# A change to a kernel

A Trainium2 kernel in raw Bass. Each change is traced through the code before it is run; then its result is given, and at the end why.

## The inputs

From the reference program:

~~~python
kernel_name = 'mk_macaron_d2_jaxref_r8_5f0de3'
~~~

The reference program's inputs, by name, type and shape:

~~~text
L0_attn_tokens: float32 [4, 512, 128]
L0_attn_norm_w: float32 [128]
L0_attn_Wq: float32 [128, 1024]
L0_attn_Wkv: float32 [128, 2048]
L0_attn_Wout: float32 [1024, 128]
L0_attn_Wg: float32 [128, 16]
L0_ffn_W1: float32 [512, 128]
L0_ffn_b1: float32 [512]
L0_ffn_W2: float32 [128, 512]
L0_ffn_b2: float32 [128]
L1_attn_ln_gamma: float32 [128]
L1_attn_ln_beta: float32 [128]
L1_attn_w_qkv: float32 [3072, 128]
L1_attn_w_out: float32 [128, 1024]
L1_attn_b_out: float32 [128]
L1_ffn_Wg: float32 [128, 8]
L1_ffn_bg: float32 [8]
L1_ffn_W1: float32 [8, 128, 512]
L1_ffn_W2: float32 [8, 512, 128]
L1_ffn_W3: float32 [8, 128, 512]
~~~

## The kernel

This version passes the check below. Parts that the changes do not touch are left out, as marked.

~~~python
import math
from contextlib import ExitStack
import concourse.bass as bass
from concourse import mybir
from concourse.bass import ds
F32 = mybir.dt.float32
F16 = mybir.dt.float16
BF16 = mybir.dt.bfloat16
I32 = mybir.dt.int32
U32 = mybir.dt.uint32
ALU = mybir.AluOpType
ACT = mybir.ActivationFunctionType
AX = mybir.AxisListType
PHASES = ("ffn", "attn0", "ffn", "moe", "attn1", "moe")
def macaron_block(nc: bass.Bass, ins, out, phases):
    tokens = ins["L0_attn_tokens"]
    NB, SEQ, D = tokens.shape
    P = 128
    TOK = NB * SEQ
    NT = TOK // P
    TPB = SEQ // P
    CH = 512
    NCH = TOK // CH
    TPC = CH // P
    INNER = ins["L0_attn_Wq"].shape[1]
    HEADS = ins["L0_attn_Wg"].shape[1]
    DH = INNER // HEADS
    PAIRS = HEADS // 2
    ITEMS = NB * PAIRS
    DFF = ins["L0_ffn_W1"].shape[0]
    FB = DFF // P
    EXPERTS, _, H = ins["L1_ffn_W1"].shape
    HB = H // P
    TOPK = 2
    PARTS = 2
    HNT = NT // PARTS
    HCH = NCH // PARTS
    HT = (TOPK * TOK // PARTS + EXPERTS * (P - 1)) // P
    ETILES = PARTS * HT
    W_UP = 64.0
# ... lines 41 to 47 left out
    with ctx:
# ... lines 49 to 52 left out
        X = sb("X", [P, NT, D], F32)
# ... lines 54 to 65 left out
        before = sb("before", [P, P], F16)
# ... lines 67 to 104 left out
        top8 = sb("top8", [P, NT, 8], F32)
        idx8 = sb("idx8", [P, NT, 8], U32)
        iota_e = sb("iota_e", [P, HNT, EXPERTS], F32)
        upto = sb("upto", [P, EXPERTS, EXPERTS], F32)
# ... lines 109 to 119 left out
        def carve(shape, dt):
            size = math.prod(shape)
            words = size if dt in (F32, I32, U32) else size // 2
            at = used[0]
            used[0] += words
            assert used[0] <= ARENA, used[0]
            v = arena[:, at:at + words]
            if dt != F32:
                v = v.bitcast(dt)
            names = "abcdef"[:len(shape)]
            if len(shape) > 1:
                v = v.rearrange(f"p ({' '.join(names)}) -> p {' '.join(names)}",
                                **{c: s for c, s in zip(names, shape)})
            return v
# ... lines 134 to 144 left out
        VH = carve([RING, TPB, 2, DH + 2], F16)
        VL = carve([RING, TPB, 2, DH], F16)
# ... lines 147 to 152 left out
        MX = carve([TPB, 2, DH], F16)
        O32 = carve([TPB, 2, DH], F32)
# ... lines 155 to 157 left out
        osc = carve([2, 2, TPB], F32)
        masked = carve([2, CH], BF16)
        MX_DONE = (0, 2, 6, 8)
        TRI_AT = (0, DH - 2, 2 * (DH - 2))
        TRI_W = (DH - 2, DH - 2, P - 2 * (DH - 2))
        BIG = 60000.0
        used[0] = 18224
        Yt = carve([NCH, TOPK, TPC, D], F32)
        used[0] = 18224
        in_row = carve([TOPK * HNT, P], F16)
        in_tile = carve([TOPK * HNT, 4, HT], F16)
        rank_sb = carve([HNT + 1, EXPERTS], F32)
# ... lines 170 to 172 left out
        at_i = carve([2, TOPK, HNT], I32)
        at_h = carve([2, TOPK, HNT], F16)
        wh_r = carve([2, TOPK, HNT], F16)
        tile_h = carve([TOPK, HNT], F16)
        idxf = carve([TOPK, HNT], F32)
        hot = carve([TOPK, HNT, EXPERTS], F32)
        hoth = carve([HNT, EXPERTS], F16)
        prod = carve([TOPK, HNT, EXPERTS], F32)
        first = carve([TOPK, HNT], F32)
        wts = carve([4, HNT], F32)
        posf = carve([TOPK, HNT], F32)
        posi = carve([TOPK, HNT], I32)
# ... lines 185 to 190 stand in the diff
        used[0] = ARENA - 1024
        YS = carve([YRING, D], F32)
        tile_ei = carve([64], I32)
        row_i = carve([2, ETILES], I32)
        wup = carve([ETILES], F32)
        used[0] = walk_at
        XG = carve([XRING, D], F32)
        XTt = carve([2, 2, P], F16)
        SA = carve([2, H], F32)
        GL = carve([GRING, HB, P], F16)
# ... lines 201 to 206 stand in the diff
        s_x_in = [sem("x_in0"), sem("x_in1"), sem("x_in2"), sem("x_in3")]
        s_small_in = sem("small_in")
        s_b1_in = sem("b1_in")
        s_b1_set = sem("b1_set")
        s_f_in = sem("f_in")
# ... lines 212 to 216 left out
        s_dve_step = sem("dve_step")
# ... lines 218 to 243 left out
        s_x_half = sem("x_half")
        s_x_moe = sem("x_moe")
# ... lines 246 to 256 left out
        s_v_lo = sem("v_lo")
# ... lines 258 to 280 left out
        s_r_exp = sem("r_exp")
        s_r_hot = sem("r_hot")
# ... lines 283 to 288 left out
        s_r_got = sem("r_got")
# ... lines 290 to 307 left out
        s_y_got = [sem("y_got0"), sem("y_got1"), sem("y_got2"), sem("y_got3")]
# ... lines 309 to 312 left out
            def step(ins):
                n[0] += 1
                ins.then_inc(chain, 1)
                eng.wait_ge(chain, n[0])
# ... lines 317 to 346 left out
        RANK_BANK, SUM_BANK, WEIGHT_BANK = (0, 6), (3, 7), (2, 6)
# ... lines 348 to 399 left out
        LAGS = (0, 1, 2, 3, 4)
        TURNS = ITEMS + LAGS[-1]
# ... lines 402 to 412 left out
        KEY_AT = {k: UNIT_AT[u] + at for u, unit in enumerate(EXP_UNITS) for k, at in unit}
# ... lines 414 to 421 left out
        def second_weights(i):
            bank = ps[:, 6 + i % 2, :]
# ... lines 424 to 431 left out
        def _(sp):
# ... lines 433 to 441 left out
            for c in range(1, NCH):
                sp.dma_start(X[:, TPC * c:TPC * (c + 1), :], x_in[:, TPC * c:TPC * (c + 1), :]).then_inc(s_x_in[c], 16)
# ... lines 444 to 465 left out
            def moe(n, m):
                for c in range(NCH):
                    sp.wait_ge(s_ln_xn, NORM_NO[n, c])
                    at = c % HCH * CH
                    sp.dma_start(x_rows[c // HCH][at:at + CH].rearrange("(p t) d -> p t d", t=TPC),
                                 XN[:, TPC * c:TPC * (c + 1), :]).then_inc(s_x_rows[c // HCH], 16)
                for h in range(PARTS):
                    for k in range(YRING):
                        sp.wait_ge(s_y_out[k], moved(m, k, HT * (h + 1)))
                    for c in range(HCH * h, HCH * (h + 1)):
                        for j in range(TOPK):
                            at = j * TOK + c * CH
                            sp.dma_start(Yt[:, c, j],
                                         y_rows[at:at + CH].rearrange("(p t) d -> p t d", t=TPC)
                                         ).then_inc(s_y_got[c], 16)
# ... lines 481 to 483 left out
            def stored(h):
                for c in range(HCH * h, HCH * (h + 1)):
                    sp.wait_ge(s_x_moe, TOPK * (NCH + c + 1))
                    sp.dma_start(x_out[:, TPC * c:TPC * (c + 1), :], X[:, TPC * c:TPC * (c + 1), :]
# ... lines 488 to 492 left out
        def _(pool):
# ... lines 494 to 496 left out
            step(g.affine_select(out=ident[:], in_=ones32[:], pattern=[[-1, P]], compare_op=ALU.is_equal, fill=0.0,
# ... lines 498 to 505 left out
            def rstd_of(n, c):
                pool.wait_ge(s_ln_mv, NORM_NO[n, c])
                t4 = slice(TPC * c, TPC * (c + 1))
                mean, var = mv[:, t4, 0], mv[:, t4, 1]
                twice = {1: RMS_EPS, 4: LN_EPS}.get(n)
                g.tensor_scalar(pw[:, 1, t4], mean, -1.0, None, ALU.mult)
                if twice is None:
                    step(g.tensor_scalar(pw[:, 0, t4], var, LN_EPS, None, ALU.add))
                else:
                    step(g.tensor_scalar(pw[:, 0, t4], var, 1.0 + twice, LN_EPS * twice, ALU.mult, ALU.add))
                step(g.tensor_tensor(rstd[:, t4], pw[:, 0, t4], neghalf[:, t4], ALU.pow))
                g.tensor_tensor(shift[:, t4], pw[:, 1, t4], rstd[:, t4], ALU.mult).then_inc(s_ln_rstd, 1)
            def base_add(n, c, row):
                pool.wait_ge(s_ln_xn, NORM_NO[n, c])
                xs = X[:, TPC * c:TPC * (c + 1), :]
                g.tensor_tensor(xs, xs, row.unsqueeze(1).broadcast_to([P, TPC, D]), ALU.add).then_inc(s_x_based, 1)
            def head_low(i):
                _, src, hi, lo, _ = heads[i]
                pool.wait_ge(s_e_up, i - 1)
                g.tensor_tensor(lo, src, hi, ALU.subtract).then_inc(s_lo_pool, 1)
            def quarter_low(q):
# ... lines 527 to 539 stand in the diff
            def attention_masks():
                step(g.memset(sel[:], 0.0))
                step(g.memset(sel[0:1], 1.0))
                step(g.memset(sel[DH:DH + 1], 1.0))
                g.memset(lift[:], EXP_LIFT)
                step(g.memset(mask_qk[:], 0.0))
                step(g.affine_select(out=mask_qk[:, CH - P:CH], in_=mask_qk[:, CH - P:CH], pattern=[[-1, P]],
                                     compare_op=ALU.is_ge, fill=NEG, base=0, channel_multiplier=1))
            def score_steps():
                g.memset(tri[:], BIG)
                step(g.memset(tri_2, BIG))
                for j, c in enumerate(TRI_AT):
                    g.affine_select(out=tri[:, j], in_=tri[:, j], pattern=[[1, P]], compare_op=ALU.is_ge, fill=0.0,
                                    base=-c, channel_multiplier=-1)
                    ins_ = g.affine_select(out=tri_2[:, j], in_=tri_2[:, j], pattern=[[1, P]], compare_op=ALU.is_ge,
                                           fill=0.0, base=DH - c, channel_multiplier=-1)
                step(ins_)
                step(g.tensor_copy(tri[DH:P], tri_2[DH:P]))
                step(g.memset(tri[0:1], 1.0))
                g.memset(tri[DH:DH + 1], 1.0).then_inc(s_tri_set, 1)
                pool.wait_ge(s_tri_set, 1)
            def step_rows(a):
                rows = MX[:, :, :, 1:DH - 1]
                pool.wait_ge(s_att_set, a + 1)
                for n_, c in enumerate(TRI_AT):
                    if 3 * a + n_ > 0:
                        pool.wait_ge(s_mx_set, 3 * a + n_)
                    g.affine_select(out=rows, in_=rows, pattern=[[0, TPB], [0, 2], [1, DH - 2]],
                                    compare_op=ALU.not_equal, fill=BIG, base=c, channel_multiplier=-1
                                    ).then_inc(s_mx_set, 1)
            def routing_tables():
# ... lines 571 to 573 left out
                g.iota(iota_e[:], pattern=[[0, HNT], [1, EXPERTS]], base=0, channel_multiplier=0,
# ... lines 575 to 578 left out
                for h in range(PARTS):
                    g.iota(pad_row[:, HT * h:HT * (h + 1)], pattern=[[P, HT]],
                           base=TOPK * TOK + 1 + h * (HT * P - HCH * CH), channel_multiplier=1,
                           allow_small_or_imprecise_dtypes=True)
                step(g.memset(upto[:], 1.0))
# ... lines 584 to 586 left out
                step(g.affine_select(out=upto[:], in_=upto[:], pattern=[[1, EXPERTS], [-1, EXPERTS]],
# ... lines 588 to 591 left out
            step(g.tensor_scalar(b2h[:], b2h[:], 0.5, None, ALU.mult))
# ... lines 593 to 600 left out
            def attention(a, turns=range(TURNS)):
                def body(t):
                    p, m, s, v, o = items(t)
                    if s is not None:
                        j = ITEMS * a + s
                        b = s & 1
                        for u in range(3 if s < ITEMS - 1 else 2):
                            cols = slice(UNIT_AT[u], UNIT_AT[u] + UNIT_W[u])
                            if u == 0:
                                pool.wait_ge(s_ph_act, j + 1)
                            elif s == ITEMS - 1:
# ... lines 612 to 615 left out
                                pool.wait_ge(s_ph_pool, 2 * (j - a) + u)
                            g.tensor_tensor(PL[:, b, :, cols], P32[:, :, cols], PH[:, b, :, cols], ALU.subtract
                                            ).then_inc(s_pl, 1)
                    if a == 0 and t == 0:
                        step_rows(a)
                    if a == 0 and t == 0:
# ... lines 622 to 629 stand in the diff
                    if t - 2 in STATS[a]:
                        n, c = STATS[a][t - 2]
                        if n == 2:
                            base_add(n, c, b2h[:])
                        if n == 4:
                            base_add(n, c, bout[:])
# ... lines 636 to 684 left out
        def _(act):
            a_ = nc.scalar
            a_.dma_start(X[:, 0:TPC, :], tokens.rearrange("b (t p) d -> p (b t) d", p=P)[:, 0:TPC, :]).then_inc(s_x_in[0], 16)
            for r in (0, 32):
                a_.dma_start(T32[r:r + 1], ins["L0_ffn_b1"].rearrange("(a n) -> a n", a=1)).then_inc(s_b1_in, 16)
            def normed(n, c):
                act.wait_ge(s_ln_rstd, NORM_NO[n, c])
                for t in range(TPC * c, TPC * (c + 1)):
                    ins_ = a_.activation(XN[:, t, :], X[:, t, :], ACT.Identity, scale=rstd[:, t:t + 1],
                                         bias=shift[:, t:t + 1])
                ins_.then_inc(s_ln_xn, 1)
            def turned_x(n, c):
                act.wait_ge(s_ln_tp, NORM_NO[n, c])
                o = XTh[:, c * CH:(c + 1) * CH]
                bank = ps[:, tp_bank(n, c), :]
                if n == 1:
                    ins_ = a_.activation(o, bank, ACT.Copy, scale=normw[:])
                elif n == 4:
                    ins_ = a_.activation(o, bank, ACT.Identity, scale=gamma[:], bias=beta[:])
                else:
                    ins_ = a_.activation(o, bank, ACT.Copy)
                ins_.then_inc(s_ln_hi, 1)
            def hidden_high(f, c, k):
# ... lines 708 to 713 left out
                a_.activation(hi, ps[:, up_bank(f, c, k), :], ACT.Relu).then_inc(s_h_hi, 1)
            def ternary(k):
                act.wait_ge(s_f_tp, k + 1)
                a_.activation((F1, F2)[k][:].rearrange("p a b -> p (a b)"), ps[:, 1 + 3 * k, :], ACT.Copy
                              ).then_inc(s_f_got, 1)
            def gate_exp(c):
                act.wait_ge(s_g_ps, c + 1)
                a_.activation(gates[:, TPC * c:TPC * (c + 1), :].rearrange("p a b -> p (a b)"),
                              ps[:, gate_bank(c), 0:TPC * HEADS], ACT.Exp, scale=-1.0 / W_UP).then_inc(s_g_exp, 1)
            def head_high(i):
                _, src, hi, _, up = heads[i]
                act.wait_ge(s_wa_in[i], 16)
                ins_ = a_.activation(hi, src, ACT.Copy, scale=up)
                if i < 2:
                    ins_.then_inc(s_wa_hi, 1)
                else:
                    a_.activation(src, src, ACT.Copy, scale=up).then_inc(s_e_up, 1)
            def quarter_high(q):
                src, hi, _ = quarter(q)
                act.wait_ge(s_e_in[q // 4 % 2], 16 * (q // 8 + 1))
                a_.activation(hi, src, ACT.Copy, scale=W_UP)
                a_.activation(src, src, ACT.Copy, scale=W_UP).then_inc(s_e_up, 1)
# ... lines 736 to 738 left out
            for r in (0, 32):
                ins_ = a_.activation(b1r[r:r + 1], T32[r:r + 1], ACT.Copy, scale=W_UP)
# ... lines 741 to 763 left out
                    normed(1, 0)
                    head_high(1)
            act.wait_ge(s_wa_in[4], 32)
            a_.activation(WGh[:], wg_in[:, 0:HEADS], ACT.Copy, scale=W_UP).then_inc(s_wa_hi, 1)
            a_.activation(RGh[:], wg_in[:, HEADS:HEADS + EXPERTS], ACT.Copy, scale=W_UP).then_inc(s_wa_hi, 1)
# ... lines 769 to 775 stand in the diff
                def body(t):
                    p, m, s, v, o = items(t)
                    def exps(u):
                        j = base + s
                        act.wait_ge(s_st_ps, 3 * j + u + 1)
                        if s >= 1:
                            act.wait_ge(s_pl, 3 * (j - 1) - a + u + 1)
                        a_.activation(P32[:, :, UNIT_AT[u]:UNIT_AT[u] + UNIT_W[u]], ps[:, 4:6, 0:UNIT_W[u]], ACT.Exp,
                                      bias=lift[:]).then_inc(s_ex_p, 1)
                    def p_high():
# ... lines 786 to 789 left out
                        a_.activation(PH[:, s & 1, :, 0:CH], P32[:, :, 0:CH], ACT.Copy).then_inc(s_ph_act, 1)
                    def p_high_last(u):
                        j = base + s
                        cols = slice(UNIT_AT[u], UNIT_AT[u] + UNIT_W[u])
                        act.wait_ge(s_ex_p, 3 * j + u + 1)
                        a_.activation(PH[:, s & 1, :, cols], P32[:, :, cols], ACT.Copy).then_inc(s_ph_last, 1)
                    def q_high():
# ... lines 797 to 800 left out
                        a_.activation(QKh[:, p % RING, 0], ps[:, qv_bank(a, p), :], ACT.Copy, scale=1.0 / W_UP).then_inc(s_q_hi, 1)
                    def k_high():
                        j = base + p
                        act.wait_ge(s_k_ps, j + 1)
                        a_.activation(QKh[:, p % RING, 1], ps[:, k_bank(a, p), :], ACT.Copy, scale=1.0 / W_UP).then_inc(s_k_hi, 1)
                    def turned_high():
# ... lines 807 to 810 left out
                        a_.activation(OTh, ps[:, 7, :], ACT.Copy).then_inc(s_oth_sb, 1)
                    def v_high():
# ... lines 813 to 816 left out
                        a_.activation(VH[:, p % RING, :, :, 0:DH],
                                      ps[:, qv_bank(a, p), :].rearrange("p (a b c) -> p a b c", a=TPB, b=2), ACT.Copy,
                                      scale=1.0 / W_UP).then_inc(s_v_hi, 1)
                    def minus_max():
# ... lines 821 to 824 left out
                        a_.activation(NM[:, m & 1], ps[:, 2, :], ACT.Copy, scale=-1.0).then_inc(s_nm_sb, 1)
                    kind, n, c = fill(a, t)[:3]
                    last = s == ITEMS - 1
# ... lines 828 to 858 left out
                        v_high()
                    if t - 1 in STATS[a]:
                        normed(*STATS[a][t - 1])
                    if a == 0 and t == 0:
                        head_high(3)
                    if a == 0:
                        for q in quarters(t):
                            quarter_high(q)
                    if t == TURNS - 5:
                        chosen_exp(a, 0)
                run_items(body, turns)
            def carried(m, t):
                if m == 0:
                    if t == 0:
                        normed(2, 3)
                    if t == 2:
                        turned_x(2, 3)
# ... lines 876 to 903 left out
            def second_high(i):
                act.wait_ge(s_w_tp, i + 1)
                hi, lo, src, up = second_weights(i)
                a_.activation(hi, src, ACT.Copy, scale=up).then_inc(s_w_hi, 1)
            def moe(m):
                a_.activation(fsm[:, 1, 0:1], fsm[:, 0, 0:1], ACT.Silu)
                def token_high(t, w):
# ... lines 911 to 913 left out
                    a_.activation(XTt[:, t % 2, 0], ps[:, 0, 0:P], ACT.Copy).then_inc(s_t_hi, 1)
                def gate(t, w):
# ... lines 916 to 920 left out
                    a_.activation(SA[:, t % 2, :], ps[:, 1, :], ACT.Silu, scale=wup[:, t:t + 1]).then_inc(s_a_sb, 1)
                def product_high(t, w):
# ... lines 923 to 925 left out
                    a_.activation(GH[:, t % GRING].rearrange("p a b -> p (a b)"), ps[:, 3 + t % 2, :], ACT.Copy
                                  ).then_inc(s_g_hi, 1)
                def result(t, w):
# ... lines 929 to 932 left out
                    a_.activation(YS[:, k, :], ps[:, 5, 0:D], ACT.Copy, scale=0.5 / W_UP).then_inc(s_y_sb, 1)
# ... lines 934 to 940 left out
        def _(dve):
            v_ = nc.vector
            step = stepper(dve, s_dve_step)
            def stats(n, c):
# ... lines 945 to 948 left out
                elif n == 4:
                    dve.wait_ge(s_x_moe, TOPK * (c + 1))
                else:
                    dve.wait_ge(s_x_att, ITEMS * (n == 5) + PAIRS * (c + 1))
# ... lines 953 to 976 left out
            def x_ffn(f, c):
                dve.wait_ge(s_dn_ps, NCH * f + c + 1)
                dve.wait_ge(s_x_based, NCH * f + c + 1)
                xs = X[:, TPC * c:TPC * (c + 1), :]
                v_.scalar_tensor_tensor(xs, ps[:, dn_bank(f, c), :].rearrange("p (t d) -> p t d", t=TPC), 0.5, xs,
                                        ALU.mult, ALU.add).then_inc(s_x_ffn, 1)
            def head_low(i):
                _, src, hi, lo, up = heads[i]
                dve.wait_ge(s_wa_hi, i + 1)
                v_.scalar_tensor_tensor(lo, src, up, hi, ALU.mult, ALU.subtract).then_inc(s_wa_lo, 1)
            def gate_one(c):
                dve.wait_ge(s_g_exp, c + 1)
                gs = gates[:, TPC * c:TPC * (c + 1), :]
                v_.tensor_scalar(gs, gs, 1.0, None, ALU.add).then_inc(s_g_one, 1)
# ... lines 991 to 1021 left out
            v_.scalar_tensor_tensor(b1r[32:33], T32[32:33], W_UP, b1r[32:33], ALU.mult, ALU.subtract).then_inc(s_b1_set, 1)
# ... lines 1023 to 1041 left out
            def gate_low():
                dve.wait_ge(s_wa_hi, 4)
                v_.scalar_tensor_tensor(WGl[:], wg_in[:, 0:HEADS], W_UP, WGh[:], ALU.mult, ALU.subtract).then_inc(s_wa_lo, 1)
                v_.scalar_tensor_tensor(RGl[:], wg_in[:, HEADS:HEADS + EXPERTS], W_UP, RGh[:], ALU.mult, ALU.subtract
                                        ).then_inc(s_wa_lo, 1)
            def x_moe(m, c):
                xs = X[:, TPC * c:TPC * (c + 1), :]
                dve.wait_ge(s_y_got[c], 16 * TOPK * (m + 1))
                for j in range(TOPK):
                    if j == 0:
                        dve.wait_ge(s_x_half, NCH * m + c + 1)
                    else:
                        dve.wait_ge(s_x_moe, TOPK * (NCH * m + c) + j)
                    v_.tensor_tensor(xs, xs, Yt[:, c, j], ALU.add).then_inc(s_x_moe, 1)
            def attention(a, turns=range(TURNS)):
# ... lines 1057 to 1059 left out
                def body(t):
# ... lines 1061 to 1076 left out
                    def q_low():
                        j, r = base + p, p % RING
                        dve.wait_ge(s_q_hi, j + 1)
                        v_.scalar_tensor_tensor(QKl[:, r, 0], ps[:, qv_bank(a, p), :], 1.0 / W_UP, QKh[:, r, 0], ALU.mult,
                                                ALU.subtract).then_inc(s_q_lo, 1)
                    def k_low():
                        j, r = base + p, p % RING
                        dve.wait_ge(s_k_hi, j + 1)
                        v_.scalar_tensor_tensor(QKl[:, r, 1], ps[:, k_bank(a, p), :], 1.0 / W_UP, QKh[:, r, 1], ALU.mult,
                                                ALU.subtract).then_inc(s_k_lo, 1)
                    def p_low_last():
                        cols = slice(UNIT_AT[2], UNIT_AT[2] + UNIT_W[2])
                        dve.wait_ge(s_ph_last, 2 * (a + 1))
                        v_.tensor_tensor(PL[:, s & 1, :, cols], P32[:, :, cols], PH[:, s & 1, :, cols], ALU.subtract
                                         ).then_inc(s_pl_last, 1)
                    def turned_low():
                        dve.wait_ge(s_oth_sb, base + o + 1)
                        v_.tensor_tensor(OTl, ps[:, 7, :], OTh, ALU.subtract).then_inc(s_otl_sb, 1)
                    def v_low():
                        r = p % RING
                        dve.wait_ge(s_v_hi, base + p + 1)
                        v_.scalar_tensor_tensor(VL[:, r].rearrange("p a b c -> p (a b) c"),
                                                ps[:, qv_bank(a, p), :].rearrange("p (a c) -> p a c", a=2 * TPB),
                                                1.0 / W_UP,
                                                VH[:, r].rearrange("p a b c -> p (a b) c")[:, :, 0:DH],
                                                ALU.mult, ALU.subtract
                                                ).then_inc(s_v_lo, 1)
                    def evacuate():
                        j = base + v
                        dve.wait_ge(s_av_ps, j + 1)
                        o4 = ps[:, 6:8, 0:TPB * (DH + 1)].rearrange("p x (a b) -> p x a b", a=TPB)
                        den = o4[:, :, :, DH]
                        if a == 0:
                            q = seq_of(v) * TPB
                            h = (v % PAIRS) * 2
                            dve.wait_ge(s_g_one, seq_of(v) + 1)
                            v_.tensor_tensor(osc[:, 0], den, gates[:, q:q + TPB, h:h + 2].rearrange("p a x -> p x a"),
                                             ALU.mult).then_inc(s_o_f, 1)
# ... lines 1115 to 1120 left out
                        v_.tensor_tensor(O32.rearrange("p a x c -> p x a c"), o4[:, :, :, 0:DH],
                                         osc[:, 1].unsqueeze(3).broadcast_to([P, 2, TPB, DH]), ALU.mult
                                         ).then_inc(s_o_ev, 1)
                    def add_out():
# ... lines 1125 to 1129 left out
                        q = seq_of(o) * TPB
                        xs = X[:, q:q + TPB, :]
                        v_.scalar_tensor_tensor(xs, ps[:, 1, :].rearrange("p (t d) -> p t d", t=TPB), 1.0 / W_UP, xs,
                                                ALU.mult, ALU.add).then_inc(s_x_att, 1)
# ... lines 1134 to 1137 left out
                        q_low()
                        if not late_k(a, t):
                            k_low()
                    if m is not None:
                        maxima(1)
                    if t == TURNS - 1:
                        index_half(a, 0)
                        weight_sets(a, 0)
                    if o is not None:
                        turned_low()
                    if t == TURNS - 3:
                        rows_half(a, 0, 1)
                        places_half(a, 0, 1)
                    if t == TURNS - 2:
                        rows_half(a, 0, 0)
                        places_half(a, 0, 0)
                    if t == TURNS - 1:
                        tiles_half(a, 0)
# ... lines 1156 to 1161 left out
                    if kind == "up":
                        hidden_low(1, n, c)
                    if kind == "down":
                        x_ffn(n, c)
                    if kind == "gate":
                        gate_one(c)
                    if kind == "route":
                        route(n, c)
                    if t == TURNS - 6:
                        chosen_half(a, 0)
                    if t == TURNS - 5:
                        hot_half(a, 0)
                    if v is not None:
                        evacuate()
                    if s == ITEMS - 1:
                        p_low_last()
                    if p is not None:
                        v_low()
                    if o is not None:
                        add_out()
                    if a == 0 and t == 0:
                        gate_low()
                    if t in STATS[a]:
                        stats(*STATS[a][t])
                    if t == TURNS - 4:
                        counts_half(a, 0)
                        ranks_half(a, 0)
                    if t == TURNS - 3:
                        weights_half(a, 0)
                    if t == TURNS - 1:
                        homes_half(a, 0)
                        stats(2 + 3 * a, 3)
# ... lines 1194 to 1234 stand in the diff
                                 at_h[:, 1, j].unsqueeze(2).broadcast_to([P, HNT, P]), ALU.is_equal)
            def places_half(m, h, j):
                blk = slice(j * HNT, (j + 1) * HNT)
                half = [P, HNT, HT]
                step(v_.tensor_tensor(in_tile[:, blk, 1, :], tile_no[:].unsqueeze(1).broadcast_to(half),
                                      at_h[:, 0, j].unsqueeze(2).broadcast_to(half), ALU.is_equal))
                v_.tensor_tensor(in_tile[:, blk, 0, :], in_tile[:, blk, 1, :],
                                 token_1[:].unsqueeze(2).broadcast_to(half), ALU.mult).then_inc(s_r_row, 1)
            def index_half(m, h):
                w = PARTS * m + h
                at = slice(HT * h, HT * (h + 1))
                bank = SUM_BANK[h]
                dve.wait_ge(s_r_sum, w + 1)
                step(v_.tensor_scalar(row_f[:, 0, :], ps[:, bank, 0:HT], -1.0, 0.0, ALU.add, ALU.max))
                v_.tensor_copy(row_i[:, 0, at], row_f[:, 0, :]).then_inc(s_r_index, 1)
            def tiles_half(m, h):
                at = slice(HT * h, HT * (h + 1))
                step(v_.tensor_tensor(tile_e8, tile_no[:].unsqueeze(2).broadcast_to([P, HT, EXPERTS]),
                                      cnt[:, 2, :].unsqueeze(1).broadcast_to([P, HT, EXPERTS]), ALU.is_ge))
                step(v_.tensor_reduce(tile_e[:, 0, 0:HT], tile_e8, AX.X, ALU.add))
                step(v_.tensor_scalar(tile_e[:, 1, 0:HT], tile_e[:, 0, 0:HT], float(EXPERTS - 1), float(H),
                                      ALU.min, ALU.mult))
                v_.tensor_copy(tile_ei[:, at], tile_e[:, 1, 0:HT]).then_inc(s_r_tile, 1)
# ... lines 1258 to 1267 stand in the diff
                for k in range(2):
                    v_.tensor_tensor(in_tile[:, :, 2 + k, :], in_tile[:, :, 1, :],
                                     w_r[:, k].unsqueeze(2).broadcast_to(every), ALU.mult).then_inc(s_r_wset, 1)
            def homes_half(m, h):
                w = PARTS * m + h
                at = slice(HT * h, HT * (h + 1))
                bank = SUM_BANK[h]
                step(v_.tensor_copy(sorted_ps.rearrange("p a b -> p (a b)"), ps[:, bank, 0:2 * HT]))
                v_.scalar_tensor_tensor(row_f[:, 1, :], sorted_ps[:, 1, :], float(TOK), sorted_ps[:, 0, :],
                                        ALU.mult, ALU.add)
                step(v_.scalar_tensor_tensor(row_f[:, 2, :], sorted_ps[:, 0, :], 0.0, pad_row[:, at], ALU.is_equal,
                                             ALU.mult))
                step(v_.scalar_tensor_tensor(row_f[:, 3, :], row_f[:, 1, :], float(HCH * CH * h - 1), row_f[:, 2, :], ALU.add,
                                             ALU.add))
                v_.tensor_copy(row_i[:, 1, at], row_f[:, 3, :]).then_inc(s_r_home, 1)
                bank = WEIGHT_BANK[h]
                dve.wait_ge(s_r_wsum, w + 1)
                step(v_.tensor_copy(wrow, ps[:, bank, 0:HT]))
                step(v_.tensor_tensor(wrow, wrow, ps[:, bank, HT:2 * HT], ALU.add))
                v_.tensor_scalar(wup[:, at], wrow, 1.0 / W_UP, None, ALU.mult).then_inc(s_r_weight, 1)
            def routed(m, t):
                if t == 0:
                    chosen_half(m, 1)
                    hot_half(m, 1)
                if t == 1:
                    counts_half(m, 1)
                if t == 2:
                    ranks_half(m, 1)
                if t == 3:
                    rows_half(m, 1, 1)
# ... lines 1298 to 1312 left out
            def second_low(i):
                dve.wait_ge(s_w_hi, i + 1)
                hi, lo, src, up = second_weights(i)
                v_.scalar_tensor_tensor(lo, src, up, hi, ALU.mult, ALU.subtract).then_inc(s_w_lo, 1)
            def x_halved(n, m, c):
                xs = X[:, TPC * c:TPC * (c + 1), :]
                dve.wait_ge(s_ln_xn, NORM_NO[n, c])
                v_.scalar_tensor_tensor(xs, XN[:, TPC * c:TPC * (c + 1), :], 0.5, xs, ALU.mult, ALU.add
                                        ).then_inc(s_x_half, 1)
            def carried(m, t):
                if m == 0:
# ... lines 1324 to 1347 left out
                    if t == 37:
                        x_moe(0, 0)
# ... lines 1350 to 1365 left out
            def moe(m):
# ... lines 1367 to 1370 left out
                def product(t, w):
# ... lines 1372 to 1377 left out
                    v_.scalar_tensor_tensor(G32[:, t % 2, :], ps[:, 2, :], wup[:, t:t + 1], SA[:, t % 2, :], ALU.mult,
                                            ALU.mult).then_inc(s_g32_rdy, 1)
                def product_low(t, w):
                    g = t % GRING
                    dve.wait_ge(s_g_hi, w + 1)
                    v_.tensor_tensor(GL[:, g].rearrange("p a b -> p (a b)"), ps[:, 3 + t % 2, :],
                                     GH[:, g].rearrange("p a b -> p (a b)"), ALU.subtract).then_inc(s_g_lo, 1)
# ... lines 1385 to 1392 left out
        def _(pe):
# ... lines 1394 to 1406 left out
            def up(f, c, k):
                u, bank = NCH * FB * f + FB * c + k, up_bank(f, c, k)
# ... lines 1409 to 1418 left out
                mm(ps[:, bank, :], F1[:, k, :], XTl[:, c * CH:(c + 1) * CH], start=False, stop=True).then_inc(s_up_ps, 1)
# ... lines 1420 to 1430 left out
            def gate(c):
# ... lines 1432 to 1434 left out
                for i in range(TPC):
                    tok = slice((TPC * c + i) * P, (TPC * c + i + 1) * P)
                    split_mm(ps[:, gate_bank(c), i * HEADS:(i + 1) * HEADS], XTh[:, tok], XTl[:, tok], WGh[:], WGl[:],
                             s_g_ps if i == TPC - 1 else None)
            def route(m, c):
                pe.wait_ge(s_ln_lo, NORM_NO[3 + 2 * m, c])
                for t in range(TPC * c, TPC * (c + 1)):
                    tok = slice(t * P, (t + 1) * P)
# ... lines 1443 to 1476 left out
            def attention(a, turns=range(TURNS)):
                base = a * ITEMS
                pe.wait_ge(s_att_set, a + 1)
                def body(t):
                    p, m, s, v, o = items(t)
                    def project_q():
# ... lines 1483 to 1487 left out
                        if p >= 1:
                            pe.wait_ge(s_v_lo, j)
# ... lines 1490 to 1500 left out
                    def project_v():
# ... lines 1502 to 1505 left out
                        for i in range(TPB):
                            k = seq_of(p) * SEQ + i * P
                            tok = slice(k, k + P)
# ... lines 1509 to 1554 left out
                    def scores(u):
# ... lines 1556 to 1567 left out
                        for n_, (k, at) in enumerate(EXP_UNITS[u]):
# ... lines 1569 to 1577 left out
                            if w > P:
                                for x in range(2):
                                    rows = slice(x * DH, (x + 1) * DH)
                                    mm(ps[:, 4 + x, at + P:at + w], sel[rows], NM[rows, s & 1, (k + 1) * P:SEQ],
                                       start=False, stop=False)
                            for g_, (c, n) in enumerate(zip(TRI_AT, TRI_W)):
                                for x in range(2):
                                    rows = slice(x * DH, (x + 1) * DH)
                                    ins_ = mm(ps[:, 4 + x, at + c:at + c + n], tri[rows, g_],
# ... lines 1587 to 1589 left out
                    def outputs(x):
                        j, r, b = base + v, v % RING, v & 1
                        if x == 0:
                            pe.wait_ge(s_pl, 3 * j + 3 - a - (v == ITEMS - 1))
                            if v == ITEMS - 1:
# ... lines 1595 to 1599 left out
                        for i in range(TPB):
                            c = i * (DH + 1)
                            for k in range(i + 1):
                                at = KEY_AT[k] + (i - k) * P
                                ph_, pl_ = PH[:, b, x, at:at + P], PL[:, b, x, at:at + P]
                                mm(ps[:, 6 + x, c:c + DH + 1], ph_, VH[:, r, k, x, 0:DH + 1], start=(k == 0), stop=False)
                                mm(ps[:, 6 + x, c:c + DH], ph_, VL[:, r, k, x, :], start=False, stop=False)
                                ins_ = mm(ps[:, 6 + x, c:c + DH + 1], pl_, VH[:, r, k, x, 0:DH + 1], start=False,
# ... lines 1608 to 1610 left out
                    def turn_outputs():
                        pe.wait_ge(s_o_ev, base + o + 1)
                        for i in range(TPB):
# ... lines 1614 to 1616 left out
                    def project_out():
# ... lines 1618 to 1626 left out
                        for i in range(TPB):
                            blk = slice(i * P, (i + 1) * P)
                            split_mm(ps[:, 1, i * D:(i + 1) * D], OTh[:, blk], OTl[:, blk],
                                     WOh[:, o % PAIRS], WOl[:, o % PAIRS], s_op_ps if i == TPB - 1 else None)
# ... lines 1631 to 1641 left out
                        scores(1)
                    if m is not None:
                        maxima(1)
                    if late_k(a, t):
                        project_k()
                    if p is not None:
                        project_v()
                    filled()
                    if t == TURNS - 4:
                        pe.wait_ge(s_v_lo, base + ITEMS)
                        ranks_half(a, 0)
                    if s is not None:
                        scores(2)
                    if m is not None:
                        maxima(2)
                    if v is not None:
                        outputs(0)
                    if m is not None:
                        max_rows()
                    if v is not None:
                        outputs(1)
                    if t == TURNS - 2:
                        sums_half(a, 0)
                    if t == TURNS - 1:
                        weights_half(a, 0)
                    if o is not None:
                        project_out()
                run_items(body, turns)
            def ranks_half(m, h):
                w = PARTS * m + h
                bank = RANK_BANK[h]
                pe.wait_ge(s_r_hot, w + 1)
                mm(ps[:, bank, 0:HNT * EXPERTS], before[:], hoth.rearrange("p t e -> p (t e)"), start=True, stop=False)
                mm(ps[:, bank, HNT * EXPERTS:(HNT + 1) * EXPERTS], onesh[:], hoth[:, 0, :], start=False, stop=False)
                for t in range(HNT):
                    n_ = HNT - t - (t == 0)
                    ins_ = mm(ps[:, bank, (t + 1) * EXPERTS:(t + 1 + n_) * EXPERTS].rearrange("p (t e) -> p t e", e=EXPERTS),
                              onesh[:], hoth[:, t, :].unsqueeze(1).broadcast_to([P, n_, EXPERTS]), start=False,
                              stop=(t == HNT - 1))
                ins_.then_inc(s_r_rank, 1)
            def sums_half(m, h):
                w = PARTS * m + h
                for j in (1, 0):
                    pe.wait_ge(s_r_row, TOPK * w + 2 - j)
# ... lines 1686 to 1691 left out
            def weights_half(m, h):
                w = PARTS * m + h
                pe.wait_ge(s_r_wset, 2 * (w + 1))
                for b in range(TOPK * HNT):
                    ins_ = mm(ps[:, WEIGHT_BANK[h], 0:2 * HT], in_row[:, b, :],
                              in_tile[:, b, 2:4, :].rearrange("p a b -> p (a b)"),
                              start=(b == 0), stop=(b == TOPK * HNT - 1))
                ins_.then_inc(s_r_wsum, 1)
            def routed(m, t):
                if t == 1:
                    ranks_half(m, 1)
# ... lines 1703 to 1754 left out
            def moe(m):
                pe.wait_ge(s_r_tile, PARTS * m + 1)
                offsets = []
                def load_offsets(t):
                    _, at = nc.values_load_multi_w_load_instructions(
# ... lines 1760 to 1811 left out
def kernel(**inputs):
# ... lines 1813 to 1822 left out
    shape = inputs["L0_attn_tokens"].shape
# ... lines 1824 to 1826 left out
~~~

## The check

Each version is built for the chip and then run in the instruction-level simulator with its race detector on. The run must end, and the outputs must be finite and agree with the reference within bounds. A version can fail by a data race, a semaphore race, a deadlock, NaN or inf, wrong values, a read of memory that it has not written, or a refusal by the build. The simulator fills memory that was never written with NaN and refuses most reads of bytes that still belong to an earlier tile.

## Change 1, to the kernel above

~~~diff
--- before.py
+++ after.py
@@ -185,6 +185,8 @@
         cnt_i = carve([2, EXPERTS], I32)
         cnt = carve([4, EXPERTS], F32)
         cum = carve([EXPERTS, EXPERTS], F32)
+        tally = carve([4, EXPERTS], F32)
+        offs = carve([HNT, EXPERTS], F32)
         tile_e8 = carve([HT, EXPERTS], F32)
         tile_e = carve([2, 64], F32)
         assert used[0] <= ARENA - 1024
@@ -201,6 +203,26 @@
         G32 = carve([2, H], F32)
         GH = carve([GRING, HB, P], F16)
         ps = ctx.enter_context(nc.psum_tensor("ps", [P, 8, CH], F32))
+        def scratch(bank, at, shape, dt, in_sbuf):
+            v = ps[:, bank, at:at + math.prod(shape)]
+            if dt != F32:
+                v = v.bitcast(dt)
+            names = "abcdef"[:len(shape)]
+            return v.rearrange(f"p ({' '.join(names)}) -> p {' '.join(names)}",
+                               **{c: n for c, n in zip(names, shape)}), in_sbuf
+        SPARE = TPB * (DH + 1)
+        idxf = scratch(6, SPARE, [TOPK, HNT], F32, idxf)
+        hot_0 = scratch(6, SPARE + 80, [HNT, EXPERTS], F32, hot[:, 0])
+        tally = scratch(6, SPARE + 16, [4, EXPERTS], F32, tally)
+        wts = scratch(6, SPARE + 48, [4, HNT], F32, wts)
+        prod = scratch(0, 128, [TOPK, HNT, EXPERTS], F32, prod)
+        offs = scratch(0, 400, [HNT, EXPERTS], F32, offs)
+        cum = scratch(0, 256, [EXPERTS, EXPERTS], F32, cum)
+        posf = scratch(0, 320, [TOPK, HNT], F32, posf)
+        posi = scratch(0, 336, [TOPK, HNT], I32, posi)
+        at_i = scratch(0, 352, [2, TOPK, HNT], I32, at_i)
+        cnt_i = scratch(0, 384, [2, EXPERTS], I32, cnt_i)
+        rank_sb = (ps[:, 0, 0:(HNT + 1) * EXPERTS].rearrange("p (t e) -> p t e", e=EXPERTS), rank_sb)
         x_rows = [nc.dram_tensor("x_rows0", (HCH * CH, D), F32).ap(),
                   nc.dram_tensor("x_rows1", (HCH * CH, D), F32).ap()]
         y_rows = nc.dram_tensor("y_rows", (TOPK * TOK + ETILES * P, D), F32).ap()
@@ -527,13 +549,13 @@
                 src, hi, lo = quarter(q)
                 pool.wait_ge(s_e_up, 2 + q + 1)
                 g.tensor_tensor(lo, src, hi, ALU.subtract).then_inc(s_lo_pool, 1)
-            def x_moe(c):
-                pool.wait_ge(s_y_got[c], 16 * TOPK)
-                pool.wait_ge(s_x_half, c + 1)
-                for j in range(TOPK):
-                    pool.wait_ge(s_x_moe, TOPK * c + j)
-                    xs = X[:, TPC * c:TPC * (c + 1), :]
-                    g.tensor_tensor(xs, xs, Yt[:, c, j], ALU.add).then_inc(s_x_moe, 1)
+            def x_added(c, j):
+                if j == 0:
+                    pool.wait_ge(s_y_got[c], 16 * TOPK)
+                    pool.wait_ge(s_x_half, c + 1)
+                pool.wait_ge(s_x_moe, TOPK * c + j)
+                xs = X[:, TPC * c:TPC * (c + 1), :]
+                g.tensor_tensor(xs, xs, Yt[:, c, j], ALU.add).then_inc(s_x_moe, 1)
             def attention_set():
                 g.memset(MX, 0.0)
                 g.memset(VH, 1.0).then_inc(s_att_set, 1)
@@ -622,8 +644,11 @@
                         score_steps()
                         head_low(3)
                         routing_tables()
-                    if a == 1 and 1 <= t < NCH:
-                        x_moe(t)
+                    if a == 1 and t == 0:
+                        x_added(1, 0)
+                        x_added(1, 1)
+                    if a == 1 and 2 <= t < 6:
+                        x_added(1 + t // 2, t % 2)
                     if a == 0:
                         for q in quarters(t):
                             quarter_low(q)
@@ -769,7 +794,7 @@
             def chosen_exp(m, h):
                 w = PARTS * m + h
                 act.wait_ge(s_r_exp, 2 * w + 1)
-                a_.activation(wts[:, 1, :], wts[:, 0, :], ACT.Tanh, scale=0.5).then_inc(s_r_exp, 1)
+                a_.activation(wts[h][:, 1, :], wts[h][:, 0, :], ACT.Tanh, scale=0.5).then_inc(s_r_exp, 1)
             def attention(a, turns=range(TURNS)):
                 base = a * ITEMS
                 act.wait_ge(s_att_set, a + 1)
@@ -1194,41 +1219,46 @@
                 run_items(body, turns)
             def chosen_half(m, h):
                 tok = slice(HNT * h, HNT * (h + 1))
-                v_.tensor_tensor(wts[:, 0, :], top8[:, tok, 1], top8[:, tok, 0], ALU.subtract).then_inc(s_r_exp, 1)
+                step(v_.tensor_copy(wts[h][:, 2, :], top8[:, tok, 0]))
+                v_.tensor_tensor(wts[h][:, 0, :], top8[:, tok, 1], wts[h][:, 2, :], ALU.subtract).then_inc(s_r_exp, 1)
                 for j in range(TOPK):
-                    ins_ = v_.tensor_copy(idxf[:, j, :], idx8[:, tok, j])
+                    ins_ = v_.tensor_copy(idxf[h][:, j, :], idx8[:, tok, j])
                 step(ins_)
             def hot_half(m, h):
                 for j in range(TOPK):
                     ins_ = v_.tensor_tensor(hot[:, j], iota_e[:],
-                                            idxf[:, j, :].unsqueeze(2).broadcast_to([P, HNT, EXPERTS]), ALU.is_equal)
+                                            idxf[h][:, j, :].unsqueeze(2).broadcast_to([P, HNT, EXPERTS]), ALU.is_equal)
+                if h == 0:
+                    ins_ = v_.tensor_tensor(hot_0[h], iota_e[:],
+                                            idxf[h][:, 0, :].unsqueeze(2).broadcast_to([P, HNT, EXPERTS]), ALU.is_equal)
                 step(ins_)
-                v_.tensor_tensor(hoth, hot[:, 0], hot[:, 1], ALU.add).then_inc(s_r_hot, 1)
+                v_.tensor_tensor(hoth, hot_0[h], hot[:, 1], ALU.add).then_inc(s_r_hot, 1)
             def counts_half(m, h):
                 w = PARTS * m + h
                 dve.wait_ge(s_r_rank, w + 1)
-                v_.tensor_copy(rank_sb.rearrange("p t e -> p (t e)"), ps[:, RANK_BANK[h], 0:(HNT + 1) * EXPERTS]
-                               ).then_inc(s_r_got, 1)
-                dve.wait_ge(s_r_got, w + 1)
-                step(v_.tensor_scalar(cnt[:, 0, :], rank_sb[:, HNT], float(P - 1), None, ALU.add))
-                step(v_.tensor_copy(cnt_i[:, 0, :], cnt[:, 0, :]))
-                step(v_.tensor_scalar(cnt_i[:, 1, :], cnt_i[:, 0, :], int(math.log2(P)), None, ALU.logical_shift_right))
-                step(v_.tensor_copy(cnt[:, 1, :], cnt_i[:, 1, :]))
-                step(v_.tensor_tensor(cum, upto[:], cnt[:, 1, :].unsqueeze(1).broadcast_to([P, EXPERTS, EXPERTS]),
+                if h == 1:
+                    v_.tensor_copy(rank_sb[h].rearrange("p t e -> p (t e)"), ps[:, RANK_BANK[h], 0:(HNT + 1) * EXPERTS]
+                                   ).then_inc(s_r_got, 1)
+                    dve.wait_ge(s_r_got, m + 1)
+                step(v_.tensor_scalar(tally[h][:, 0, :], rank_sb[h][:, HNT], float(P - 1), None, ALU.add))
+                step(v_.tensor_copy(cnt_i[h][:, 0, :], tally[h][:, 0, :]))
+                step(v_.tensor_scalar(cnt_i[h][:, 1, :], cnt_i[h][:, 0, :], int(math.log2(P)), None, ALU.logical_shift_right))
+                step(v_.tensor_copy(tally[h][:, 1, :], cnt_i[h][:, 1, :]))
+                step(v_.tensor_tensor(cum[h], upto[:], tally[h][:, 1, :].unsqueeze(1).broadcast_to([P, EXPERTS, EXPERTS]),
                                       ALU.mult))
-                step(v_.tensor_reduce(cnt[:, 2, :], cum, AX.X, ALU.add))
-                step(v_.tensor_tensor(cnt[:, 3, :], cnt[:, 2, :], cnt[:, 1, :], ALU.subtract))
-                step(v_.tensor_scalar(cnt[:, 3, :], cnt[:, 3, :], float(P), None, ALU.mult))
+                step(v_.tensor_reduce(cnt[:, 2, :], cum[h], AX.X, ALU.add))
+                step(v_.tensor_tensor(tally[h][:, 2, :], cnt[:, 2, :], tally[h][:, 1, :], ALU.subtract))
+                step(v_.tensor_scalar(cnt[:, 3, :], tally[h][:, 2, :], float(P), None, ALU.mult))
             def ranks_half(m, h):
-                step(v_.tensor_tensor(prod[:, 0], rank_sb[:, 0:HNT],
+                step(v_.tensor_tensor(offs[h], rank_sb[h][:, 0:HNT],
                                       cnt[:, 3, :].unsqueeze(1).broadcast_to([P, HNT, EXPERTS]), ALU.add))
-                step(v_.tensor_tensor(prod[:, 1], prod[:, 0], hot[:, 1], ALU.mult))
-                step(v_.tensor_tensor(prod[:, 0], prod[:, 0], hot[:, 0], ALU.mult))
-                step(v_.tensor_reduce(posf, prod, AX.X, ALU.add))
-                step(v_.tensor_copy(posi, posf))
-                v_.tensor_scalar(at_i[:, 0], posi, int(math.log2(P)), None, ALU.logical_shift_right)
-                step(v_.tensor_scalar(at_i[:, 1], posi, P - 1, None, ALU.bitwise_and))
-                step(v_.tensor_copy(at_h, at_i))
+                step(v_.tensor_tensor(prod[h][:, 1], offs[h], hot[:, 1], ALU.mult))
+                step(v_.tensor_tensor(prod[h][:, 0], offs[h], hot[:, 0], ALU.mult))
+                step(v_.tensor_reduce(posf[h], prod[h], AX.X, ALU.add))
+                step(v_.tensor_copy(posi[h], posf[h]))
+                v_.tensor_scalar(at_i[h][:, 0], posi[h], int(math.log2(P)), None, ALU.logical_shift_right)
+                step(v_.tensor_scalar(at_i[h][:, 1], posi[h], P - 1, None, ALU.bitwise_and))
+                step(v_.tensor_copy(at_h, at_i[h]))
             def rows_half(m, h, j):
                 blk = slice(j * HNT, (j + 1) * HNT)
                 v_.tensor_tensor(in_row[:, blk, :], row_no[:].unsqueeze(1).broadcast_to([P, HNT, P]),
@@ -1258,10 +1288,10 @@
             def weights_half(m, h):
                 w = PARTS * m + h
                 dve.wait_ge(s_r_exp, 2 * w + 2)
-                v_.tensor_scalar(wts[:, 2, :], wts[:, 1, :], -0.5, 0.5, ALU.mult, ALU.add)
-                step(v_.tensor_scalar(wts[:, 3, :], wts[:, 1, :], 0.5, 0.5, ALU.mult, ALU.add))
-                step(v_.tensor_copy(wh_r[:, 0], wts[:, 2:4, :]))
-                step(v_.tensor_tensor(wh_r[:, 1], wts[:, 2:4, :], wh_r[:, 0], ALU.subtract))
+                v_.tensor_scalar(wts[h][:, 2, :], wts[h][:, 1, :], -0.5, 0.5, ALU.mult, ALU.add)
+                step(v_.tensor_scalar(wts[h][:, 3, :], wts[h][:, 1, :], 0.5, 0.5, ALU.mult, ALU.add))
+                step(v_.tensor_copy(wh_r[:, 0], wts[h][:, 2:4, :]))
+                step(v_.tensor_tensor(wh_r[:, 1], wts[h][:, 2:4, :], wh_r[:, 0], ALU.subtract))
             def weight_sets(m, h):
                 every = [P, TOPK * HNT, HT]
                 w_r = wh_r.rearrange("p k j t -> p k (j t)")
~~~

### Trace

1. Hunks in order.
- Arena: adds `tally` [4, EXPERTS] and `offs` [HNT, EXPERTS].
- `scratch`: twelve names become pairs, index 0 in PSUM bank 6 or 0 and index 1 in SBUF.
- Pool: `x_moe(c)` becomes `x_added(c, j)`, spread over turns 0, 2, 3, 4 and 5 of attention 1.
- ACT: `chosen_exp` uses `wts[h]`.
- DVE: `chosen_half`, `hot_half`, `counts_half`, `ranks_half` and `weights_half` use the pairs. `s_r_got` is raised only for h = 1.

2. Sizes. The banks hold 512 words and split as `t=TPB`, `t=TPC` by D, with TPC = 4 and NCH = 4 (four `s_x_in`). This gives NT = 16 and HNT = 8. The DH split of 128 rows gives DH = 64. With TPB = 4, SPARE = 4 * 65 = 260. EXPERTS is taken as 8, as `tile_e8` suggests.

3. Do the views overlap? In bank 6, idxf is 260..276, tally 276..308, wts 308..340 and hot_0 340..404. `evacuate` reads 0..260. In bank 0, rank is 0..72, prod 128..256, cum 256..320, posf 320..336, posi 336..352, at_i 352..384, cnt_i 384..400 and offs 400..464. All are disjoint and below 512.

4. Arena space. ARENA is left out, but `Yt` starts at 18224 and takes 4*2*4*128 = 16384 words, so ARENA is at least 34608. The routing carves share that start. Their larger members are in_row (1024 words) and in_tile (736 with HT = 23). An extra 32 + 64 words stays far from ARENA - 1024 on the printed terms.

5. Operand legality. The Trainium skill's PSUM page allows one PSUM tensor input per VectorE instruction and 4-byte writes.
- `offs[h]` takes rank in PSUM and cnt in SBUF. Both prod writes take offs in PSUM and hot in SBUF.
- `hoth` takes hot_0 in PSUM and hot[:, 1] in SBUF.
- `tally[h][:, 2, :]` takes cnt in SBUF and tally in PSUM.
- The second `wh_r` takes wts in PSUM and wh_r in SBUF.
- The wts subtraction takes top8 in SBUF and the new copy in PSUM; this is why the copy was added.

Every PSUM output is F32 or I32. The F16 results `hoth`, `wh_r` and `at_h` stay in SBUF. No operand is refused.

6. First reads. wts row 2 is copied under `step` before the subtraction reads it. Row 0 is written before `s_r_exp`, ACT writes row 1, and `weights_half` waits for 2w + 2. For h = 0, hot_0 is written last and stepped, so hot[:, 1] in front of it on the DVE queue keeps the loop's earlier pattern. Rank words come from matmuls in `ranks_half` ahead of `s_r_rank`. For h = 1 each name resolves to SBUF and `rank_sb[1]` is filled by the copy. No unwritten bytes are found.

7. `s_r_got`. It now reaches 1 at m = 0, h = 1 and 2 at m = 1; the wait is m + 1. Each increment stands immediately before its own wait. No other printed line waits on it.

8. Pool adds. Turn 0 runs (1,0) and (1,1). Turns 2 and 3 give 1 + 1 = 2 with j = 0, 1. Turns 4 and 5 give chunk 3 with j = 0, 1. The `s_x_moe` waits are 2, 3, then 4, 5, then 6, 7. DVE's `x_moe(0, 0)` supplies the first two, so the total is 8, as before. j = 1 keeps the y_got and half waits made by j = 0 on the same queue.

9. Can the later turn 5 deadlock? DVE `stats(4, 3)` waits for 8. Pool reaches turn 5 only after its item-3 subtraction, which needs DVE maxima of turn 4. A stats(4, 3) at DVE turn 3 would close a cycle. The STATS table is left out, so this remains unresolved and carries no finding.

10. Could PE's outputs destroy the bank-6 scratch? `outputs(0)` has start at columns c..c+65 of bank 6, up to 260. The skill's PSUM page says `first_mm` clears bits over the bank and leaves unwritten data. idxf, wts and hot_0 therefore keep their values, and a value fault does not follow.

11. Is simultaneous use of bank 6 ordered? The same PSUM page warns that two engines on one bank and quadrant collide even at disjoint columns, reads included. TURNS = ITEMS + 4. At t = TURNS-6 DVE runs `chosen_half(a, 0)`, writing wts and idxf in bank 6, and only afterwards `evacuate()`, which waits for `s_av_ps` of that turn. PE's `outputs(0)` for this turn writes `ps[:, 6 + x, ...]`, and its printed gate is `s_pl`, 3*j + 3 - a, raised by Pool for an item subtracted one turn earlier. No printed signal comes from `chosen_half` to that matmul. Lines 1595 to 1599 are left out; a wait on the previous evacuation would still leave this turn's scratch writes unordered.

12. Another pair, independent of that hidden wait. At t = TURNS-5 ACT runs `chosen_exp(a, 0)`: it waits `s_r_exp` >= 2w + 1, raised at DVE's turn TURNS-6, then reads and writes `wts[0]` in bank 6. DVE in turn TURNS-6 still has idxf copies after that increment. At TURNS-5 it has `hot_half` reading idxf and writing hot_0 in bank 6, then `evacuate` reading `ps[:, 6:8, ...]`. DVE waits for Tanh only in `weights_half` at TURNS-3. Tanh and those accesses have no edge. PE's `outputs(0)` of TURNS-5 or TURNS-4 has no printed edge to Tanh either. Before the change wts, idxf and hot were SBUF, so these pairs are new.

13. Bank 0. Rank matmuls precede DVE through `s_r_rank`. Afterwards DVE works alone on it until PE or ACT returns. PE's moe waits `s_r_tile`, raised at TURNS-1, behind all this work on DVE's queue. Fill banks in the last turns are unseen.

14. Weighing. Operands, bytes, first writes and counts close. Pool's delay hangs on an unseen table. The bank-6 scratch is used by DVE and ACT while PE keeps accumulating there, with no ordering between Tanh and DVE's evacuation. The byte ranges are disjoint, so values should hold if only addresses are compared. With bank conflicts counted as races, this should be met first, in attention 0.

Verdict before the run: it fails with a data race (chance of passing: 42 in 100).

### Result

The version failed with a data race.

~~~text
PsumBankConflict: PSUM bank conflict (core 0): DVE WRITE(ps) and the earlier PE WRITE(ps) both use PSUM bank 6, partitions 0-31, and nothing orders them: the earlier instruction is PE instruction #4948 and engine DVE is only synchronized with PE instructions through #4918.
Prior Instruction I-14721 :  PE Matmult out=[dt.float32@ps_set+3267:[[4096, 128], [1, 65]]] in=[dt.float16@arena_set+14268:[[44640, 128], [1, 65]], dt.float16@arena_set+30144:[[44640, 128], [1, 128]]] start_tensor_calc=False stop_tensor_calc=True tile_size=(128, 128) tile_position=(0, 0) 
Current Instruction I-6394 : DVE TensorCopy out=[dt.float32@ps_set+3396:[[4096, 128], [1, 8]]] in=[dt.float32@top8_set:[[128, 128], [8, 8]]]  update:S[dve_step]++1
~~~

## Trying a fix

Step 11 found it. The DVE copy at ps+3396 is bank 6, column 324: row 2 of `wts[0]`, written by `chosen_half`. The earlier PE write at 3267 is column 195, block i = 3 of `outputs(0)`. DVE is synchronized only through #4918, not #4948.

~~~diff
--- before.py
+++ after.py
@@ -214,6 +214,6 @@
         idxf = scratch(6, SPARE, [TOPK, HNT], F32, idxf)
         hot_0 = scratch(6, SPARE + 80, [HNT, EXPERTS], F32, hot[:, 0])
-        tally = scratch(6, SPARE + 16, [4, EXPERTS], F32, tally)
-        wts = scratch(6, SPARE + 48, [4, HNT], F32, wts)
+        tally = scratch(0, 80, [4, EXPERTS], F32, tally)
+        wts = (wts, wts)
         prod = scratch(0, 128, [TOPK, HNT, EXPERTS], F32, prod)
         offs = scratch(0, 400, [HNT, EXPERTS], F32, offs)
@@ -1194,6 +1194,8 @@
                         route(n, c)
                     if t == TURNS - 6:
+                        dve.wait_ge(s_av_ps, base + v + 1)
                         chosen_half(a, 0)
                     if t == TURNS - 5:
+                        dve.wait_ge(s_av_ps, base + v + 1)
                         hot_half(a, 0)
                     if v is not None:
~~~

The `idxf` and `hot_0` accesses now sit between `s_av_ps` and the evacuation that raises `s_o_ev`, so PE is off bank 6. SBUF `wts` frees Tanh and `weights_half` of it; `tally` takes columns 80 to 112 of bank 0, between rank and prod, since `counts_half` follows the evacuation. The waits only come earlier in one turn. Risks are unseen: a fill using bank 0 late, a left-out `s_r_got` wait, or the STATS table. Passing is somewhat likelier than not. Chance of passing: 64 in 100.

The patched version passed the check.

The pass confirms that the bank-6 fault is gone. It was not run on a chip. The patch cures it: the write that the message names is out of bank 6, because `wts` is in SBUF. The two waits order `idxf` and `hot_0` after PE's outputs, and the later side rests on `s_o_ev`. The line that raises `s_av_ps` and the place where PE calls `turn_outputs` are left out, so both sides rest partly on unseen lines. It gives up PSUM for half 0 of `wts`, and the row-2 copy in `chosen_half` then only moves data from SBUF to SBUF. Neither the `tally` move nor the SBUF `wts` was tested alone.

## Why change 1 failed

The rule is that two engines on one PSUM bank and quadrant need an order even at disjoint columns. The message applies it, and the Trainium skill's PSUM page supports it: a VectorE write that collides with TensorE is mostly dropped. A chip run in which the two overlap would be harmed; not run.

Before the change `wts`, `idxf` and `hot` lay in SBUF. Of DVE's printed work in these turns only `evacuate()` touched the bank, behind its own `s_av_ps` wait.

The trace in hindsight. Step 11 decided it: the `s_av_ps` wait stood behind the scratch writes on DVE's queue.

Step 12 is false in part: "Tanh and those accesses have no edge". For the idxf copies of TURNS-6 a printed chain starts: they precede that turn's `evacuate`, whose `s_o_ev` PE's `turn_outputs` awaits in TURNS-5. Its last link to ACT, in `turned_high`, is left out. On printed lines the claim holds only for `hot_half` and `evacuate` of TURNS-5. Step 14 leans on that pair, while the message names the step 11 pair.

Step 4 miscounts. `Yt` takes 4*2*4*128 = 4096 words, so the printed lines put ARENA at 22320 or more, and the message's row of 44640 float16 elements is 22320 words. From 18224 to ARENA - 1024 there are then 3072 words. With EXPERTS as 8, the printed routing carves, `tally` and `offs` included, take 2808 of them before the left-out ones. The room was not large, but the version was built, so the assert held.

Step 5 gives a wrong reason for the row-2 copy. Subtracting one `top8` slice from another has no PSUM input, so it was legal without the copy even with its output in PSUM.

Steps 9 and 13 left a deadlock and the late users of bank 0 open. The patched version keeps the `x_added` turns and the rank schedule, and it passed, so neither was a fault there. Its pass also bears out step 7 on `s_r_got`, and step 10 for `idxf`, which is read after a further round of outputs in the bank.

To carry over. When scratch moves from SBUF into spare columns of a PSUM bank, look for an order, by one semaphore or a chain of them, between each scratch access and every other engine's use of that bank in the same quadrant, reads included. Disjoint columns do not separate them, and a wait placed later on the same queue comes too late.
